# A change to a kernel

A Trainium2 kernel in raw Bass. Each change is traced through the code before it is run; then its result is given, and at the end why.

## The inputs

From the reference program:

~~~python
kernel_name = 'mk_conv_preact_d1_conv_nhwc256_90a124'
_drawn_inputs = setup_inputs
def setup_inputs(seed: int = 0):
    np.random.seed(seed)
    _w = jnp.asarray
    def _rec_inputs():
        import jax
        import jax.numpy as jnp
        _gk = jax.random.key(seed)
        x = -0.0003929 + 0.9999 * jax.random.normal(jax.random.fold_in(_gk, 1), (16, 64, 64, 256), jnp.float32)
        return x
    x = _rec_inputs()
    def _L0_conv_setup():
        import jax, jax.numpy as jnp
        import numpy as np
        B, H, W, C = (16, 64, 64, 256)
        key = jax.random.key(seed)
        k1, k2, k3 = jax.random.split(key, 3)
        x = jax.random.normal(k1, (B, H, W, C), dtype=jnp.float32)
        W_qkv = jax.random.normal(k2, (C, 3 * C), dtype=jnp.float32) / np.sqrt(C)
        W_out = jax.random.normal(k3, (C, C), dtype=jnp.float32) / np.sqrt(C)
        b_out = jnp.zeros((C,), dtype=jnp.float32)
        return {'x': x, 'W_qkv': W_qkv, 'W_out': W_out, 'b_out': b_out}
    _L0_conv_all = _L0_conv_setup()
    _L0_conv_in = {k: v for k, v in _L0_conv_all.items() if k in ('W_qkv', 'W_out', 'b_out', )}
    del _L0_conv_all
    return {
        "x": x,
        "L0_conv_W_qkv": _L0_conv_in["W_qkv"],
        "L0_conv_W_out": _L0_conv_in["W_out"],
        "L0_conv_b_out": _L0_conv_in["b_out"],
    }
def setup_inputs(seed=0):
    import zlib
    import numpy as np
    out = dict(_drawn_inputs(seed))
    spreads = {'L0_conv_b_out': (0.0, 0.1)}
    factors = {}
    for name, (base, spread) in spreads.items():
        noise = np.random.default_rng([zlib.crc32(name.encode()), seed]).standard_normal(out[name].shape)
        drawn = base * np.exp(spread * noise) if base else spread * noise
        out[name] = jnp.asarray(drawn.astype(out[name].dtype))
    for name, factor in factors.items():
        out[name] = (out[name] * factor).astype(out[name].dtype)
    return out
~~~

## The kernel

This version passes the check below.

~~~python
from contextlib import ExitStack
import concourse.bass as bass
from concourse import mybir
ALU = mybir.AluOpType
ACT = mybir.ActivationFunctionType
AX_X = mybir.AxisListType.X
F32 = mybir.dt.float32
F32R = mybir.dt.float32r
P = 128
GROUPS = 32
EPS = 1e-5
TILES = 4
CH = TILES * P
NCH = 8
HALF = NCH // 2
DOUBLED = (0, 1, 2)
EMIT_ORDER = (3, 4, 5, 6, 7, 0, 1, 2)
X_SLOTS = 4
E_SLOTS = 3
S_SLOTS = 4
O_SLOTS = 4
XS_AFTER = {0: (4, 8), 2: (8, 12), 3: (12, 16)}
def build(nc: bass.Bass, xt: bass.AP, xn: bass.AP, w: bass.AP, b_out: bass.AP, out: bass.AP):
    B, _, _, CB, _ = xt.shape
    C = CB * P
    GC = C // GROUPS
    assert CB == 2 and xt.shape[1] == NCH and P % GC == 0 and B % 4 == 0 and B >= 8
    xt_chunks = xt.rearrange("b j p c n -> (b j) p (c n)")
    xt_halves = xt.rearrange("b j p c n -> (b j) p c n")
    xn_chunks = xn.rearrange("b j p t c -> (b j) p (t c)")
    out_halves = out.rearrange("b j h p n -> (b j h) p n")
    with ExitStack() as ctx:
        def sb(name, shape, dt=F32):
            return ctx.enter_context(nc.sbuf_tensor(name, shape, dt))
        def psum(name, shape):
            return ctx.enter_context(nc.psum_tensor(name, shape, F32))
        def sem(name):
            return ctx.enter_context(nc.semaphore(name))
        XT = NCH + len(DOUBLED)
        xt_hi = sb("xt_hi", [P, XT, CB, CH], F32R)
        with nc.sbuf_tensor("xt_raw", [P, XT, CB, CH], F32) as xt_raw:
            pass
        xt_lo = sb("xt_lo", [P, XT, CB, CH], F32R)
        with nc.sbuf_tensor("e_raw", [P, NCH, TILES, C], F32) as e_raw:
            pass
        e_lo = sb("e_lo", [P, NCH, TILES, C], F32R)
        e_hi = sb("e_hi", [P, E_SLOTS, TILES, C], F32R)
        x_hi = sb("x_hi", [P, X_SLOTS, TILES, C + 2], F32R)
        with nc.sbuf_tensor("x_raw", [P, X_SLOTS, TILES, C], F32) as x_raw:
            pass
        x_lo = sb("x_lo", [P, X_SLOTS, TILES, C], F32R)
        xs = sb("xs", [P, S_SLOTS, CH])
        with nc.sbuf_tensor("w_setup", [P, 2, CB, C], F32) as w_setup:
            pass
        o_stage = sb("o_stage", [P, O_SLOTS, CH])
        wv_t, wo = w_setup[:, 0], w_setup[:, 1]
        wk = sb("wk", [P, CB, C])
        wk_hi = sb("wk_hi", [P, CB, C], F32R)
        wk_lo = sb("wk_lo", [P, CB, C], F32R)
        wq_t = sb("wq_t", [P, CB, C])
        wq_r = sb("wq_r", [P, CB, C])
        wvo = sb("wvo", [P, CB, C])
        wvo_r = sb("wvo_r", [P, CB, C])
        wq_sum = sb("wq_sum", [P, C])
        b_col = sb("b_col", [P, CB])
        neg_half = sb("neg_half", [P, CB])
        one_col = sb("one_col", [P, 1])
        zero_eye = sb("zero_eye", [P, 3 * P])
        ident = zero_eye[:, P:2 * P]
        eye = [zero_eye[:, P:3 * P], zero_eye[:, 0:2 * P]]
        grp = sb("grp", [P, P])
        mx = sb("mx", [P, 2 * C])
        acc = sb("acc", [P, CB, C])
        m_full = acc
        m_hi = sb("m_hi", [P, CB, C], F32R)
        with nc.sbuf_tensor("u_sb", [P, CB, C], F32) as u_sb:
            pass
        m_lo = sb("m_lo", [P, CB, C], F32R)
        bn = sb("bn", [P, CB, NCH, 6])
        mv = sb("mv", [P, CB, 2])
        dev = sb("dev", [P, CB])
        var2 = sb("var2", [P, CB])
        var_eps = sb("var_eps", [P, CB])
        neg_mean = sb("neg_mean", [P, 2, CB])
        rstd = sb("rstd", [P, 2, CB])
        m_blk = sb("m_blk", [P, 2, CB])
        wait_holder = sb("wait_holder", [P, 1])
        m_all = sb("m_all", [P, CB])
        dm = sb("dm", [P, 2, CB])
        alpha = sb("alpha", [P, 2, CB])
        z0 = sb("z0", [P, CB])
        z = sb("z", [P, CB])
        rz = sb("rz", [P, CB])
        b_mean = sb("b_mean", [P, CB])
        bias = sb("bias", [P, CB])
        ps_k = psum("ps_k", [P, 2, 2, 2 * C])
        ps_g0 = psum("ps_g0", [P, CB, CH])
        ps_e = psum("ps_e", [P, CB, CH])
        ps_g = (ps_g0, ps_e)
        wk_loaded = sem("wk_loaded")
        w_loaded = sem("w_loaded")
        xt_loaded = [sem(f"xt_loaded{j}") for j in range(NCH)]
        x_loaded = [sem(f"x_loaded{s}") for s in range(X_SLOTS)]
        xs_loaded = [sem(f"xs_loaded{s}") for s in range(S_SLOTS)]
        stored = [sem(f"stored{s}") for s in range(O_SLOTS)]
        filled = sem("filled")
        consts_ready = sem("consts_ready")
        setup_ps = sem("setup_ps")
        setup_sb = sem("setup_sb")
        bn_done = sem("bn_done")
        mv_ready = sem("mv_ready")
        mean_ps = sem("mean_ps")
        mean_read = sem("mean_read")
        var2_ready = sem("var2_ready")
        var_ps = sem("var_ps")
        var_eps_ready = sem("var_eps_ready")
        rstd_ready = sem("rstd_ready")
        wk_hi_ready = sem("wk_hi_ready")
        wk_ready = sem("wk_ready")
        wvo_r_ready = sem("wvo_r_ready")
        xt_hi_ready = sem("xt_hi_ready")
        xt_lo_ready = sem("xt_lo_ready")
        x_hi_ready = sem("x_hi_ready")
        x_lo_ready = sem("x_lo_ready")
        k_ps = sem("k_ps")
        k_out = sem("k_out")
        max_done = sem("max_done")
        t_ps = sem("t_ps")
        m_blk_ready = sem("m_blk_ready")
        bc_ps = sem("bc_ps")
        m_all_ready = sem("m_all_ready")
        dm_ready = sem("dm_ready")
        alpha_ready = sem("alpha_ready")
        sub_done = sem("sub_done")
        e_ready = sem("e_ready")
        e_hi_ready = sem("e_hi_ready")
        e_lo_ready = sem("e_lo_ready")
        g_ps = sem("g_ps")
        acc0_ready = sem("acc0_ready")
        z0_ready = sem("z0_ready")
        z_ready = sem("z_ready")
        rz_ready = sem("rz_ready")
        wq_r_ready = sem("wq_r_ready")
        acc_ready = sem("acc_ready")
        u_ps = sem("u_ps")
        u_ready = sem("u_ready")
        m_ps = sem("m_ps")
        m_hi_ready = sem("m_hi_ready")
        m_full_ready = sem("m_full_ready")
        m_lo_ready = sem("m_lo_ready")
        b_mean_ready = sem("b_mean_ready")
        bias_ps = sem("bias_ps")
        bias_ready = sem("bias_ready")
        e_ps = sem("e_ps")
        o_ready = sem("o_ready")
        def slot(j, parity):
            return NCH + DOUBLED.index(j) if parity and j in DOUBLED else j
        def images(engine, period):
            for b in range(B):
                period(b, b % 2, b < B - 1, b < B - 2)
        block = ctx.enter_context(nc.Block())
        @block.sync
        def _(sp):
            def row(ap, n):
                return ap[bass.ds(n, 1)].rearrange("a p n -> (a p) n")
            def load_xt(b, parity, j):
                sp.dma_start(xt_raw[:, slot(j, parity)].rearrange("p c n -> p (c n)"),
                             row(xt_chunks, b * NCH + j)).then_inc(xt_loaded[j], 16)
            def load_x(b, j):
                sp.dma_start(x_raw[:, j % X_SLOTS].rearrange("p t c -> p (t c)"),
                             row(xn_chunks, b * NCH + j)).then_inc(x_loaded[j % X_SLOTS], 16)
            def load_xs(b, q):
                src = xt_halves[bass.ds(b * NCH + q // CB, 1)][:, :, q % CB, :].rearrange("a p n -> (a p) n")
                sp.dma_start(xs[:, q % S_SLOTS, :], src).then_inc(xs_loaded[q % S_SLOTS], 16)
            def store(b, u, h):
                sp.wait_ge(o_ready, b * (CB * NCH) + CB * u + h + 1)
                q = CB * u + h
                sp.dma_start(row(out_halves, b * (NCH * CB) + EMIT_ORDER[u] * CB + h),
                             o_stage[:, q % O_SLOTS, :]).then_inc(stored[q % O_SLOTS], 16)
            for j in range(NCH):
                load_xt(0, 0, j)
            sp.dma_start(wk[:], w[:, 0]).then_inc(wk_loaded, 16)
            for i, to in enumerate((wq_t[:], wv_t, wo)):
                sp.dma_start(to, w[:, i + 1]).then_inc(w_loaded, 16)
            sp.dma_start(b_col[:], b_out).then_inc(w_loaded, 16)
            for j in range(X_SLOTS):
                load_x(0, j)
            for j in DOUBLED:
                sp.wait_ge(bn_done, CB * (j + 1))
                sp.wait_ge(xt_hi_ready, j + 1)
                load_xt(1, 1, j)
            for q in range(S_SLOTS):
                load_xs(1, q)
            for q in range(S_SLOTS, CB * NCH):
                sp.wait_ge(bn_done, NCH * CB + q - S_SLOTS + 1)
                load_xs(1, q)
            def period(b, parity, more, more2):
                for j in range(X_SLOTS, NCH):
                    sp.wait_ge(g_ps, b * NCH + (j - X_SLOTS + 1))
                    load_x(b, j)
                if more2:
                    for q in range(S_SLOTS):
                        sp.wait_ge(bn_done, b * (NCH * CB) + 2 * NCH * CB - S_SLOTS + q + 1)
                        load_xs(b + 2, q)
                if more:
                    for j in range(X_SLOTS):
                        sp.wait_ge(g_ps, b * NCH + (j + NCH - X_SLOTS + 1))
                        load_x(b + 1, j)
                for u, j in enumerate(EMIT_ORDER):
                    if more2 or (more and j not in DOUBLED):
                        sp.wait_ge(e_ps, b * (CB * NCH) + CB * u + CB)
                        if j in DOUBLED:
                            load_xt(b + 2, parity, j)
                        else:
                            load_xt(b + 1, 1 - parity, j)
                    for h in range(CB):
                        store(b, u, h)
                    if more2 and u in XS_AFTER:
                        for q in range(*XS_AFTER[u]):
                            sp.wait_ge(bn_done, b * (NCH * CB) + 2 * NCH * CB + q - S_SLOTS + 1)
                            load_xs(b + 2, q)
            images(sp, period)
            for s in stored:
                sp.wait_ge(s, 16 * B * NCH * CB // O_SLOTS)
        @block.gpsimd
        def _(pool):
            nc.gpsimd.memset(one_col[:], 1.0).then_inc(consts_ready, 1)
            nc.gpsimd.memset(neg_half[:], -0.5).then_inc(consts_ready, 1)
            nc.gpsimd.memset(x_hi[:].bitcast(F32)[:, :, :, C:C + 2], 1.0).then_inc(consts_ready, 1)
            nc.gpsimd.memset(zero_eye[:], 0.0).then_inc(filled, 1)
            pool.wait_ge(filled, 1)
            nc.gpsimd.affine_select(out=ident, in_=ident, compare_op=ALU.not_equal, fill=1.0, base=0,
                                    pattern=[[-1, P]], channel_multiplier=1).then_inc(consts_ready, 1)
            nc.gpsimd.memset(grp[:], 1.0 / GC).then_inc(filled, 1)
            pool.wait_ge(filled, 2)
            g3 = grp[:].rearrange("p (g i) -> p g i", i=GC)
            nc.gpsimd.affine_select(out=g3, in_=g3, compare_op=ALU.is_ge, fill=0.0, base=0,
                                    pattern=[[-GC, P // GC], [0, GC]], channel_multiplier=1).then_inc(filled, 1)
            pool.wait_ge(filled, 3)
            nc.gpsimd.affine_select(out=g3, in_=g3, compare_op=ALU.is_ge, fill=0.0, base=GC - 1,
                                    pattern=[[GC, P // GC], [0, GC]], channel_multiplier=-1).then_inc(consts_ready, 1)
            def xt_low(b, parity, j, first=False):
                pool.wait_ge(xt_hi_ready, b * NCH + (j + 1))
                if first:
                    pool.wait_ge(bn_done, CB * (j + 1))
                s = slot(j, parity)
                nc.gpsimd.tensor_tensor(xt_lo[:, s], xt_raw[:, s], xt_hi[:, s].bitcast(F32),
                                        ALU.subtract).then_inc(xt_lo_ready, 1)
            def x_low(b, j):
                pool.wait_ge(x_hi_ready, b * NCH + (j + 1))
                s = j % X_SLOTS
                nc.gpsimd.tensor_tensor(x_lo[:, s], x_raw[:, s], x_hi[:, s, :, 0:C].bitcast(F32),
                                        ALU.subtract).then_inc(x_lo_ready, 1)
            def rstd_of(b, parity):
                pool.wait_ge(var_eps_ready, b + 1)
                nc.gpsimd.tensor_tensor(rstd[:, parity], var_eps[:], neg_half[:], ALU.pow).then_inc(rstd_ready, 1)
            for j in range(5):
                xt_low(0, 0, j, first=True)
            rstd_of(0, 0)
            pool.wait_ge(wk_ready, 1)
            for j in range(5, NCH):
                xt_low(0, 0, j, first=True)
            for j in range(X_SLOTS):
                x_low(0, j)
            def period(b, parity, more, more2):
                n, np_ = b + 1, 1 - parity
                if more:
                    xt_low(n, np_, 0)
                    xt_low(n, np_, 1)
                for j in range(HALF, NCH):
                    x_low(b, j)
                    if j == HALF and more:
                        rstd_of(n, np_)
                if more:
                    pool.wait_ge(wk_ready, n + 1)
                    xt_low(n, np_, 2)
                    for j in range(X_SLOTS):
                        x_low(n, j)
                    for j in range(3, NCH):
                        xt_low(n, np_, j)
            images(pool, period)
        @block.tensor
        def _(pe):
            def k_mm(parity, j, t, ws, xs_, c, start, stop):
                return nc.tensor.matmul(ps_k[:, j % 2, t // 2, (t % 2) * C:(t % 2 + 1) * C],
                                        (xt_hi, xt_lo)[xs_][:, slot(j, parity), c, t * P:(t + 1) * P],
                                        (wk_hi, wk_lo)[ws][:, c, :],
                                        start=start, stop=stop, skip_group_check=True)
            def keys_high(b, parity, j, t0, t1):
                if t0 == 0:
                    pe.wait_ge(xt_hi_ready, b * NCH + (j + 1))
                    if j == 0:
                        pe.wait_ge(wk_ready, b + 1)
                    if j >= 2:
                        pe.wait_ge(max_done, b * (2 * NCH) + (2 * j - 2))
                for t in range(t0, t1):
                    for ws in (0, 1):
                        for c in range(CB):
                            k_mm(parity, j, t, ws, 0, c, t % 2 == 0 and ws == 0 and c == 0, False)
            def keys_low(b, parity, j, t0, t1):
                pe.wait_ge(xt_lo_ready, b * NCH + (j + 1))
                for t in range(t0, t1):
                    for c in range(CB):
                        last = k_mm(parity, j, t, 0, 1, c, False, c == CB - 1)
                    if t % 2 == 1:
                        last.then_inc(k_ps, 1)
            def keys(b, parity, j):
                keys_high(b, parity, j, 0, TILES)
                keys_low(b, parity, j, 0, TILES)
            def keys_tiles(b, parity, j, t0, t1):
                for t in range(t0, t1):
                    keys_high(b, parity, j, t, t + 1)
                    keys_low(b, parity, j, t, t + 1)
            def turn_max(b, blk):
                to = (ps_g0, ps_k[:, 0])[blk]
                pe.wait_ge(max_done, b * (2 * NCH) + (NCH * blk + NCH))
                for d in range(CB):
                    for h in range(2):
                        last = nc.tensor.transpose(to[:, 0, (2 * d + h) * P:(2 * d + h + 1) * P],
                                                   mx[:, h * C + d * P:h * C + (d + 1) * P], ident)
                last.then_inc(t_ps, 1)
            def spread_max(b, blk):
                to = (ps_g0, ps_k[:, 0])[blk]
                pe.wait_ge(m_blk_ready, b * 2 + (blk + 1))
                for d in range(CB):
                    last = nc.tensor.matmul(to[:, 1, d * P:(d + 1) * P],
                                            m_blk[:, blk, d:d + 1].broadcast_to([P, P]), ident,
                                            start=(d == 0), stop=True, skip_group_check=True)
                last.then_inc(bc_ps, 1)
            def stats_mean(b):
                pe.wait_ge(mv_ready, b + 1)
                nc.tensor.matmul(ps_k[:, 1, 0, 0:CB], grp[:], mv[:, :, 0], start=True, stop=True).then_inc(mean_ps, 1)
            def stats_var(b):
                pe.wait_ge(var2_ready, b + 1)
                nc.tensor.matmul(ps_k[:, 1, 1, 0:CB], grp[:], var2[:], start=True, stop=True).then_inc(var_ps, 1)
            def gather_high(b, j):
                pe.wait_ge(e_hi_ready, b * NCH + (j + 1))
                if j == 0:
                    pe.wait_ge(sub_done, b * NCH + HALF)
                if j == HALF and not (isinstance(b, int) and b == 0):
                    pe.wait_ge(o_ready, b * (CB * NCH))
                pe.wait_ge(x_lo_ready, b * NCH + (j + 1))
                for t in range(TILES):
                    for d in range(CB):
                        w_ = e_hi[:, j % E_SLOTS, t, d * P:(d + 1) * P]
                        nc.tensor.matmul(ps_g[j // HALF][:, d, 0:C + 2], w_, x_hi[:, j % X_SLOTS, t, :],
                                         start=(j % HALF == 0 and t == 0), stop=False, skip_group_check=True)
                        nc.tensor.matmul(ps_g[j // HALF][:, d, 0:C], w_, x_lo[:, j % X_SLOTS, t, :],
                                         start=False, stop=False, skip_group_check=True)
            def gather_low(b, j):
                pe.wait_ge(e_lo_ready, b * NCH + (j + 1))
                for t in range(TILES):
                    for d in range(CB):
                        last = nc.tensor.matmul(ps_g[j // HALF][:, d, 0:C + 2], e_lo[:, j, t, d * P:(d + 1) * P],
                                                x_hi[:, j % X_SLOTS, t, :], start=False,
                                                stop=(j % HALF == HALF - 1 and t == TILES - 1),
                                                skip_group_check=True)
                last.then_inc(g_ps, 1)
            def gather(b, j):
                gather_high(b, j)
                gather_low(b, j)
            def combine_u(b):
                pe.wait_ge(wq_r_ready, b * CB + CB)
                for c in range(CB):
                    for d in range(CB):
                        if c == 0:
                            pe.wait_ge(acc_ready, b * CB + (d + 1))
                        last = nc.tensor.matmul(ps_g0[:, c, 0:C], acc[:, d, c * P:(c + 1) * P], wq_r[:, d, :],
                                                start=(d == 0), stop=(d == CB - 1))
                    last.then_inc(u_ps, 1)
            def combine_m(b):
                pe.wait_ge(wvo_r_ready, b + 1)
                pe.wait_ge(u_ready, b + 1)
                for i in range(CB):
                    for c in range(CB):
                        last = nc.tensor.matmul(ps_g0[:, i, 0:C], u_sb[:, c, i * P:(i + 1) * P], wvo_r[:, c, :],
                                                start=(c == 0), stop=(c == CB - 1))
                    last.then_inc(m_ps, 1)
            def bias_sum(b, parity):
                pe.wait_ge(m_full_ready, b + 1)
                for h in range(CB):
                    for c in range(CB):
                        last = nc.tensor.matmul(ps_g0[:, 0, h:h + 1], m_full[:, c, h * P:(h + 1) * P],
                                                neg_mean[:, parity, c:c + 1], start=(h == 0 and c == 0),
                                                stop=(c == CB - 1), skip_group_check=True)
                last.then_inc(bias_ps, 1)
            def emit_high(b, parity, u, h):
                if u > 0:
                    pe.wait_ge(o_ready, b * (CB * NCH) + (CB * (u - 1) + h + 1))
                elif h == 0:
                    pe.wait_ge(m_hi_ready, b + 1)
                s = slot(EMIT_ORDER[u], parity)
                for n, x_ in enumerate((xt_hi, xt_lo)):
                    for c in range(CB):
                        nc.tensor.matmul(ps_e[:, h, :], m_hi[:, c, h * P:(h + 1) * P], x_[:, s, c, :],
                                         start=(n == 0 and c == 0), stop=False, skip_group_check=True)
            def emit_low(b, parity, u, h):
                if u == 0 and h == 0:
                    pe.wait_ge(m_lo_ready, b + 1)
                s = slot(EMIT_ORDER[u], parity)
                for c in range(CB):
                    last = nc.tensor.matmul(ps_e[:, h, :], m_lo[:, c, h * P:(h + 1) * P], xt_hi[:, s, c, :],
                                            start=False, stop=(c == CB - 1), skip_group_check=True)
                last.then_inc(e_ps, 1)
            def emit(b, parity, u):
                for h in range(CB):
                    emit_high(b, parity, u, h)
                    emit_low(b, parity, u, h)
            pe.wait_ge(consts_ready, 5)
            stats_mean(0)
            stats_var(0)
            keys(0, 0, 0)
            keys(0, 0, 1)
            pe.wait_ge(w_loaded, 64)
            for c in range(CB):
                for e in range(CB):
                    last = nc.tensor.matmul(ps_g0[:, c, 0:C], wv_t[:, e, c * P:(c + 1) * P], wo[:, e, :],
                                            start=(e == 0), stop=(e == CB - 1))
            last.then_inc(setup_ps, 1)
            for d in range(CB):
                last = nc.tensor.matmul(ps_e[:, 0, 0:C], one_col[:].broadcast_to([P, P]), wq_t[:, d, :], start=(d == 0), stop=(d == CB - 1))
            last.then_inc(setup_ps, 1)
            for j in range(2, NCH):
                keys(0, 0, j)
                if j == 4:
                    pe.wait_ge(setup_sb, 2)
                    turn_max(0, 0)
                elif j == 5:
                    spread_max(0, 0)
            def period(b, parity, more, more2):
                n, np_ = b + 1, 1 - parity
                gather_high(b, 0)
                turn_max(b, 1)
                if more:
                    stats_mean(n)
                gather_low(b, 0)
                gather_high(b, 1)
                spread_max(b, 1)
                if more:
                    stats_var(n)
                gather_low(b, 1)
                for j in range(2, NCH):
                    gather(b, j)
                if more:
                    keys_tiles(n, np_, 0, 0, 4)
                combine_u(b)
                if more:
                    keys_tiles(n, np_, 1, 0, 2)
                combine_m(b)
                if more:
                    keys_tiles(n, np_, 1, 2, 4)
                emit_high(b, parity, 0, 0)
                bias_sum(b, parity)
                emit_low(b, parity, 0, 0)
                emit_high(b, parity, 0, 1)
                emit_low(b, parity, 0, 1)
                if more:
                    keys(n, np_, 2)
                emit(b, parity, 1)
                for u in range(2, NCH):
                    emit(b, parity, u)
                    if more:
                        if u == 3:
                            turn_max(n, 0)
                        if u < NCH - 1:
                            keys(n, np_, u + 1)
                        if u == 3:
                            spread_max(n, 0)
            images(pe, period)
        @block.scalar
        def _(act):
            def xt_high(b, parity, j):
                act.wait_ge(xt_loaded[j], b * 16 + 16)
                s = slot(j, parity)
                nc.scalar.activation(xt_hi[:, s], xt_raw[:, s], ACT.Copy).then_inc(xt_hi_ready, 1)
            def x_high(b, j):
                act.wait_ge(x_loaded[j % X_SLOTS], b * 32 + 16 * (j // X_SLOTS) + 16)
                s = j % X_SLOTS
                nc.scalar.activation(x_hi[:, s, :, 0:C], x_raw[:, s], ACT.Copy).then_inc(x_hi_ready, 1)
            def keys_out(b, j, h):
                act.wait_ge(k_ps, b * (2 * NCH) + (2 * j + h + 1))
                nc.scalar.activation(e_raw[:, j, 2 * h:2 * h + 2, :].rearrange("p t c -> p (t c)"),
                                     ps_k[:, j % 2, h, :], ACT.Copy).then_inc(k_out, 1)
            def exps(b, j):
                act.wait_ge(sub_done, b * NCH + (j + 1))
                if j >= E_SLOTS:
                    act.wait_ge(g_ps, b * NCH + (j - E_SLOTS + 1))
                nc.scalar.activation(e_hi[:, j % E_SLOTS], e_raw[:, j], ACT.Exp).then_inc(e_hi_ready, 1)
                nc.scalar.activation(e_raw[:, j], e_raw[:, j], ACT.Exp).then_inc(e_ready, 1)
            def scales(b):
                act.wait_ge(dm_ready, b + 1)
                nc.scalar.activation(alpha[:], dm[:], ACT.Exp).then_inc(alpha_ready, 1)
            def wvo_scaled(b, parity):
                act.wait_ge(rstd_ready, b + 1)
                for c in range(CB):
                    last = nc.scalar.activation(wvo_r[:, c, :], wvo[:, c, :], ACT.Copy,
                                                scale=rstd[:, parity, c:c + 1])
                last.then_inc(wvo_r_ready, 1)
            def wk_high(b, parity):
                act.wait_ge(rstd_ready, b + 1)
                for c in range(CB):
                    last = nc.scalar.activation(wk_hi[:, c, :], wk[:, c, :], ACT.Copy, scale=rstd[:, parity, c:c + 1])
                last.then_inc(wk_hi_ready, 1)
            def wq_scaled(b):
                act.wait_ge(rz_ready, b + 1)
                for d in range(CB):
                    nc.scalar.activation(wq_r[:, d, :], wq_t[:, d, :], ACT.Copy,
                                         scale=rz[:, d:d + 1]).then_inc(wq_r_ready, 1)
            def emit(b, u):
                for h in range(CB):
                    act.wait_ge(e_ps, b * (CB * NCH) + (CB * u + h + 1))
                    if u == 0 and h == 0:
                        act.wait_ge(bias_ready, b + 1)
                    q = CB * u + h
                    if not (isinstance(b, int) and b == 0 and q < O_SLOTS):
                        act.wait_ge(stored[q % O_SLOTS], b * (16 * NCH * CB // O_SLOTS) + 16 * (q // O_SLOTS))
                    nc.scalar.activation(o_stage[:, q % O_SLOTS, :], ps_e[:, h, :], ACT.Identity,
                                         bias=bias[:, h:h + 1]).then_inc(o_ready, 1)
            for j in range(NCH):
                xt_high(0, 0, j)
            act.wait_ge(wk_loaded, 16)
            wk_high(0, 0)
            act.wait_ge(consts_ready, 5)
            for j in range(X_SLOTS):
                x_high(0, j)
                keys_out(0, j, 0)
                keys_out(0, j, 1)
                if j == 1:
                    act.wait_ge(setup_ps, 1)
                    nc.scalar.activation(wvo[:], ps_g0[:, :, 0:C], ACT.Copy).then_inc(setup_sb, 1)
                    act.wait_ge(setup_ps, 2)
                    nc.scalar.activation(wq_sum[:], ps_e[:, 0, 0:C], ACT.Copy).then_inc(setup_sb, 1)
            act.wait_ge(setup_sb, 2)
            for j in range(4, NCH):
                keys_out(0, j, 0)
                keys_out(0, j, 1)
                if j >= 5:
                    exps(0, j - 5)
            def period(b, parity, more, more2):
                n, np_ = b + 1, 1 - parity
                if more:
                    xt_high(n, np_, 0)
                exps(b, 3)
                if more:
                    xt_high(n, np_, 1)
                x_high(b, 4)
                scales(b)
                exps(b, 4)
                if more:
                    xt_high(n, np_, 2)
                for j in range(5, NCH):
                    x_high(b, j)
                    exps(b, j)
                if more:
                    wk_high(n, np_)
                wvo_scaled(b, parity)
                def both_out(j):
                    if more:
                        keys_out(n, j, 0)
                        keys_out(n, j, 1)
                wq_scaled(b)
                if more:
                    keys_out(n, 0, 0)
                    x_high(n, 0)
                    keys_out(n, 0, 1)
                    x_high(n, 1)
                    keys_out(n, 1, 0)
                    x_high(n, 2)
                    keys_out(n, 1, 1)
                    x_high(n, 3)
                emit(b, 0)
                both_out(2)
                emit(b, 1)
                if more:
                    xt_high(n, np_, 3)
                emit(b, 2)
                both_out(3)
                if more:
                    xt_high(n, np_, 4)
                emit(b, 3)
                if more:
                    xt_high(n, np_, 5)
                both_out(4)
                if more:
                    exps(n, 0)
                emit(b, 4)
                if more:
                    xt_high(n, np_, 6)
                both_out(5)
                if more:
                    exps(n, 1)
                emit(b, 5)
                if more:
                    xt_high(n, np_, 7)
                both_out(6)
                emit(b, 6)
                if more:
                    exps(n, 2)
                both_out(7)
                emit(b, 7)
            images(act, period)
        @block.vector
        def _(dve):
            def bn_first(j):
                dve.wait_ge(xt_loaded[j], 16)
                for c in range(CB):
                    nc.vector.bn_stats(bn[:, c, j, :], xt_raw[:, j, c, :]).then_inc(bn_done, 1)
            def bn_half(b, q):
                dve.wait_ge(xs_loaded[q % S_SLOTS], b * (16 * NCH * CB // S_SLOTS) - 16 * NCH * CB // S_SLOTS
                            + 16 * (q // S_SLOTS) + 16)
                if q == 0:
                    dve.wait_ge(mv_ready, b)
                nc.vector.bn_stats(bn[:, q % CB, q // CB, :], xs[:, q % S_SLOTS, :]).then_inc(bn_done, 1)
            def bn_sum(b):
                dve.wait_ge(bn_done, b * (NCH * CB) + NCH * CB)
                nc.vector.memset(wait_holder[:], 0.0)
                for c in range(CB):
                    last = nc.vector.bn_aggr(mv[:, c, :], bn[:, c, :, :].rearrange("p k s -> p (k s)"))
                last.then_inc(mv_ready, 1)
            def mean_of(b, parity):
                dve.wait_ge(mean_ps, b + 1)
                nc.vector.tensor_tensor(dev[:], mv[:, :, 0], ps_k[:, 1, 0, 0:CB], ALU.subtract)
                nc.vector.tensor_scalar(neg_mean[:, parity, :], ps_k[:, 1, 0, 0:CB], -1.0, None,
                                        ALU.mult).then_inc(mean_read, 1)
                dve.wait_ge(mean_read, b + 1)
                for c in range(CB):
                    last = nc.vector.tensor_scalar(var2[:, c:c + 1], dev[:, c:c + 1], dev[:, c:c + 1], mv[:, c, 1:2],
                                                   ALU.mult, ALU.add)
                last.then_inc(var2_ready, 1)
            def var_of(b):
                dve.wait_ge(var_ps, b + 1)
                nc.vector.tensor_scalar(var_eps[:], ps_k[:, 1, 1, 0:CB], EPS, None, ALU.add).then_inc(var_eps_ready, 1)
            def wk_low(b, parity):
                dve.wait_ge(wk_hi_ready, b + 1)
                for c in range(CB):
                    last = nc.vector.scalar_tensor_tensor(out=wk_lo[:, c, :], in0=wk[:, c, :],
                                                          scalar=rstd[:, parity, c:c + 1],
                                                          in1=wk_hi[:, c, :].bitcast(F32),
                                                          op0=ALU.mult, op1=ALU.subtract)
                last.then_inc(wk_ready, 1)
            def key_max(b, j, h):
                dve.wait_ge(k_out, b * (2 * NCH) + (2 * j + h + 1))
                if j % HALF == 0 and h == 0:
                    if j or not (isinstance(b, int) and b == 0):
                        dve.wait_ge(t_ps, b * 2 + j // HALF)
                    nc.vector.tensor_copy(mx[:], ps_k[:, j % 2, h, :]).then_inc(max_done, 1)
                    return
                dve.wait_ge(max_done, b * (2 * NCH) + (2 * j + h))
                nc.vector.tensor_tensor(mx[:], ps_k[:, j % 2, h, :], mx[:], ALU.max).then_inc(max_done, 1)
            def key_maxes(b, j):
                key_max(b, j, 0)
                key_max(b, j, 1)
            def block_max(b, blk):
                src = (ps_g0, ps_k[:, 0])[blk]
                dve.wait_ge(t_ps, b * 2 + (blk + 1))
                nc.vector.tensor_reduce(m_blk[:, blk, :], src[:, 0, :].rearrange("p (d n) -> p d n", d=CB),
                                        AX_X, ALU.max).then_inc(m_blk_ready, 1)
            def block_scales(b):
                dve.wait_ge(m_blk_ready, b * 2 + 2)
                nc.vector.tensor_reduce(m_all[:], m_blk[:].rearrange("p k d -> p d k"), AX_X,
                                        ALU.max).then_inc(m_all_ready, 1)
                dve.wait_ge(m_all_ready, b + 1)
                nc.vector.tensor_tensor(dm[:], m_blk[:], m_all[:].unsqueeze(1).broadcast_to([P, 2, CB]),
                                        ALU.subtract).then_inc(dm_ready, 1)
            def shift(b, j):
                blk = j // HALF
                src = (ps_g0, ps_k[:, 0])[blk]
                if j % HALF == 0:
                    dve.wait_ge(bc_ps, b * 2 + (blk + 1))
                nc.vector.tensor_tensor(e_raw[:, j], e_raw[:, j],
                                        src[:, 1, 0:C].unsqueeze(1).broadcast_to([P, TILES, C]),
                                        ALU.subtract).then_inc(sub_done, 1)
            def e_low(b, j):
                dve.wait_ge(e_ready, b * NCH + (j + 1))
                nc.vector.tensor_tensor(e_lo[:, j], e_raw[:, j], e_hi[:, j % E_SLOTS].bitcast(F32),
                                        ALU.subtract).then_inc(e_lo_ready, 1)
            def take_first(b):
                dve.wait_ge(g_ps, b * NCH + HALF)
                dve.wait_ge(alpha_ready, b + 1)
                nc.vector.tensor_tensor(z0[:], ps_g0[:, :, C], alpha[:, 0, :], ALU.mult).then_inc(z0_ready, 1)
                for d in range(CB):
                    last = nc.vector.tensor_scalar(acc[:, d, :], ps_g0[:, d, 0:C], alpha[:, 0, d:d + 1], None, ALU.mult)
                last.then_inc(acc0_ready, 1)
            def take_second(b):
                dve.wait_ge(g_ps, b * NCH + NCH)
                dve.wait_ge(z0_ready, b + 1)
                for d in range(CB):
                    last = nc.vector.scalar_tensor_tensor(out=z[:, d:d + 1], in0=ps_e[:, d, C:C + 1],
                                                          scalar=alpha[:, 1, d:d + 1], in1=z0[:, d:d + 1],
                                                          op0=ALU.mult, op1=ALU.add)
                last.then_inc(z_ready, 1)
                dve.wait_ge(z_ready, b + 1)
                nc.vector.reciprocal(rz[:], z[:]).then_inc(rz_ready, 1)
                dve.wait_ge(acc0_ready, b + 1)
                for d in range(CB):
                    nc.vector.scalar_tensor_tensor(out=acc[:, d, :], in0=ps_e[:, d, 0:C], scalar=alpha[:, 1, d:d + 1],
                                                   in1=acc[:, d, :], op0=ALU.mult, op1=ALU.add).then_inc(acc_ready, 1)
            def mean_bias(b, parity):
                nc.vector.tensor_tensor(b_mean[:], b_col[:], neg_mean[:, parity, :],
                                        ALU.subtract).then_inc(b_mean_ready, 1)
            def take_u(b, parity):
                for c in range(CB):
                    dve.wait_ge(u_ps, b * CB + (c + 1))
                    last = nc.vector.scalar_tensor_tensor(out=u_sb[:, c, :], in0=wq_sum[:],
                                                          scalar=neg_mean[:, parity, c:c + 1], in1=ps_g0[:, c, 0:C],
                                                          op0=ALU.mult, op1=ALU.add)
                last.then_inc(u_ready, 1)
            def take_m(b, parity):
                for i in range(CB):
                    dve.wait_ge(m_ps, b * CB + (i + 1))
                    last = nc.vector.scalar_tensor_tensor(out=m_hi[:, i, :], in0=ps_g0[:, i, 0:C],
                                                          scalar=rstd[:, parity, i:i + 1], in1=eye[i],
                                                          op0=ALU.mult, op1=ALU.add)
                last.then_inc(m_hi_ready, 1)
                for i in range(CB):
                    last = nc.vector.scalar_tensor_tensor(out=m_full[:, i, :], in0=ps_g0[:, i, 0:C],
                                                          scalar=rstd[:, parity, i:i + 1], in1=eye[i],
                                                          op0=ALU.mult, op1=ALU.add)
                last.then_inc(m_full_ready, 1)
                dve.wait_ge(m_hi_ready, b + 1)
                dve.wait_ge(m_full_ready, b + 1)
                nc.vector.tensor_tensor(m_lo[:], m_full[:], m_hi[:].bitcast(F32), ALU.subtract).then_inc(m_lo_ready, 1)
            def bias_of(b):
                dve.wait_ge(bias_ps, b + 1)
                dve.wait_ge(b_mean_ready, b + 1)
                if not (isinstance(b, int) and b == 0):
                    dve.wait_ge(o_ready, b * (CB * NCH))
                nc.vector.tensor_tensor(bias[:], ps_g0[:, 0, 0:CB], b_mean[:], ALU.add).then_inc(bias_ready, 1)
            for j in range(NCH):
                bn_first(j)
            bn_sum(0)
            mean_of(0, 0)
            var_of(0)
            wk_low(0, 0)
            for j in range(HALF):
                key_maxes(0, j)
                for q in range(2 * j, 2 * j + 2):
                    bn_half(1, q)
            for q in range(8, 12):
                bn_half(1, q)
            block_max(0, 0)
            key_maxes(0, 4)
            for q in range(12, 14):
                bn_half(1, q)
            shift(0, 0)
            key_maxes(0, 5)
            shift(0, 1)
            for q in range(14, 16):
                bn_half(1, q)
            shift(0, 2)
            key_maxes(0, 6)
            e_low(0, 0)
            shift(0, 3)
            key_maxes(0, 7)
            e_low(0, 1)
            bn_sum(1)
            e_low(0, 2)
            def period(b, parity, more, more2):
                n, np_ = b + 1, 1 - parity
                def bn_halves(q0, q1):
                    if more2:
                        for q in range(q0, q1):
                            bn_half(b + 2, q)
                block_max(b, 1)
                if more:
                    mean_of(n, np_)
                block_scales(b)
                mean_bias(b, parity)
                shift(b, 4)
                e_low(b, 3)
                if more:
                    var_of(n)
                shift(b, 5)
                e_low(b, 4)
                take_first(b)
                shift(b, 6)
                e_low(b, 5)
                shift(b, 7)
                e_low(b, 6)
                e_low(b, 7)
                if more:
                    wk_low(n, np_)
                take_second(b)
                if more:
                    key_max(n, 0, 0)
                take_u(b, parity)
                if more:
                    key_max(n, 0, 1)
                take_m(b, parity)
                bias_of(b)
                if not more:
                    return
                key_maxes(n, 1)
                bn_halves(0, 4)
                key_maxes(n, 2)
                bn_halves(4, 8)
                key_maxes(n, 3)
                block_max(n, 0)
                bn_halves(8, 12)
                shift(n, 0)
                key_maxes(n, 4)
                shift(n, 1)
                e_low(n, 0)
                bn_halves(12, 14)
                shift(n, 2)
                key_maxes(n, 5)
                e_low(n, 1)
                bn_halves(14, 16)
                shift(n, 3)
                key_maxes(n, 6)
                if more2:
                    bn_sum(b + 2)
                key_maxes(n, 7)
                e_low(n, 2)
            images(dve, period)
def kernel(**inputs):
    import numpy as np
    import concourse.bacc as bacc
    from concourse.bass_utils import run_bass_kernel_spmd
    x = np.asarray(inputs["x"])
    B, H, W, C = x.shape
    CB = C // P
    xt = np.ascontiguousarray(x.reshape(B, NCH, CH, CB, P).transpose(0, 1, 4, 3, 2))
    xn = np.ascontiguousarray(x.reshape(B, NCH, TILES, P, C).transpose(0, 1, 3, 2, 4))
    w_qkv, w_out = np.asarray(inputs["L0_conv_W_qkv"]), np.asarray(inputs["L0_conv_W_out"])
    parts = (w_qkv[:, C:2 * C], w_qkv[:, 0:C].T, w_qkv[:, 2 * C:3 * C].T, w_out)
    w = np.ascontiguousarray(np.stack([a.reshape(CB, P, C).transpose(1, 0, 2) for a in parts], axis=1))
    b_out = np.ascontiguousarray(np.asarray(inputs["L0_conv_b_out"]).reshape(CB, P).T)
    nc = bacc.Bacc("TRN2", target_bir_lowering=False, num_devices=1)
    arrays, args = {}, []
    for name, a in (("xt", xt), ("xn", xn), ("w", w), ("b_out", b_out)):
        arrays[f"in_{name}_dram"] = a
        args.append(nc.dram_tensor(f"in_{name}_dram", a.shape, mybir.dt.from_np(a.dtype), kind="ExternalInput").ap())
    o = nc.dram_tensor("out_0_dram", (B, NCH, CB, P, CH), F32, kind="ExternalOutput").ap()
    build(nc, *args, o)
    r = run_bass_kernel_spmd(nc, [arrays], core_ids=[0])
    got = np.asarray(r.results[0]["out_0_dram"]).reshape(B, NCH, CB, P, CH)
    return np.ascontiguousarray(got.transpose(0, 1, 4, 2, 3)).reshape(B, H, W, C)
~~~

## The check

Each version is built for the chip and then run in the instruction-level simulator with its race detector on. The run must end, and the outputs must be finite and agree with the reference within bounds. A version can fail by a data race, a semaphore race, a deadlock, NaN or inf, wrong values, a read of memory that it has not written, or a refusal by the build. The simulator fills memory that was never written with NaN and refuses most reads of bytes that still belong to an earlier tile.

## Change 1, to the kernel above

~~~diff
--- before.py
+++ after.py
@@ -99,6 +99,7 @@
         ps_g = (ps_g0, ps_e)
         wk_loaded = sem("wk_loaded")
         w_loaded = sem("w_loaded")
+        b_loaded = sem("b_loaded")
         xt_loaded = [sem(f"xt_loaded{j}") for j in range(NCH)]
         x_loaded = [sem(f"x_loaded{s}") for s in range(X_SLOTS)]
         xs_loaded = [sem(f"xs_loaded{s}") for s in range(S_SLOTS)]
@@ -180,9 +181,9 @@
             for j in range(NCH):
                 load_xt(0, 0, j)
             sp.dma_start(wk[:], w[:, 0]).then_inc(wk_loaded, 16)
-            for i, to in enumerate((wq_t[:], wv_t, wo)):
-                sp.dma_start(to, w[:, i + 1]).then_inc(w_loaded, 16)
-            sp.dma_start(b_col[:], b_out).then_inc(w_loaded, 16)
+            for i, to in ((2, wv_t), (3, wo), (1, wq_t[:])):
+                sp.dma_start(to, w[:, i]).then_inc(w_loaded, 16)
+            sp.dma_start(b_col[:], b_out).then_inc(b_loaded, 16)
             for j in range(X_SLOTS):
                 load_x(0, j)
             for j in DOUBLED:
@@ -266,13 +267,15 @@
                 n, np_ = b + 1, 1 - parity
                 if more:
                     xt_low(n, np_, 0)
-                    xt_low(n, np_, 1)
+                    if b:
+                        rstd_of(n, np_)
                 for j in range(HALF, NCH):
                     x_low(b, j)
-                    if j == HALF and more:
+                if more:
+                    if not b:
                         rstd_of(n, np_)
-                if more:
                     pool.wait_ge(wk_ready, n + 1)
+                    xt_low(n, np_, 1)
                     xt_low(n, np_, 2)
                     for j in range(X_SLOTS):
                         x_low(n, j)
@@ -409,38 +412,43 @@
             pe.wait_ge(consts_ready, 5)
             stats_mean(0)
             stats_var(0)
-            keys(0, 0, 0)
-            keys(0, 0, 1)
-            pe.wait_ge(w_loaded, 64)
+            pe.wait_ge(w_loaded, 32)
             for c in range(CB):
                 for e in range(CB):
                     last = nc.tensor.matmul(ps_g0[:, c, 0:C], wv_t[:, e, c * P:(c + 1) * P], wo[:, e, :],
                                             start=(e == 0), stop=(e == CB - 1))
             last.then_inc(setup_ps, 1)
+            for j in range(HALF):
+                keys(0, 0, j)
+            pe.wait_ge(w_loaded, 48)
             for d in range(CB):
-                last = nc.tensor.matmul(ps_e[:, 0, 0:C], one_col[:].broadcast_to([P, P]), wq_t[:, d, :], start=(d == 0), stop=(d == CB - 1))
+                last = nc.tensor.matmul(ps_e[:, 0, 0:C], one_col[:].broadcast_to([P, P]), wq_t[:, d, :],
+                                        start=(d == 0), stop=(d == CB - 1))
             last.then_inc(setup_ps, 1)
-            for j in range(2, NCH):
+            pe.wait_ge(setup_sb, 1)
+            turn_max(0, 0)
+            keys(0, 0, 4)
+            spread_max(0, 0)
+            for j in range(5, NCH):
                 keys(0, 0, j)
-                if j == 4:
-                    pe.wait_ge(setup_sb, 2)
-                    turn_max(0, 0)
-                elif j == 5:
-                    spread_max(0, 0)
             def period(b, parity, more, more2):
                 n, np_ = b + 1, 1 - parity
                 gather_high(b, 0)
                 turn_max(b, 1)
-                if more:
+                if more and b:
                     stats_mean(n)
                 gather_low(b, 0)
                 gather_high(b, 1)
                 spread_max(b, 1)
-                if more:
+                if more and b:
                     stats_var(n)
                 gather_low(b, 1)
                 for j in range(2, NCH):
                     gather(b, j)
+                    if j == 5 and not b:
+                        stats_mean(1)
+                    if j == 6 and not b:
+                        stats_var(1)
                 if more:
                     keys_tiles(n, np_, 0, 0, 4)
                 combine_u(b)
@@ -521,16 +529,14 @@
             act.wait_ge(wk_loaded, 16)
             wk_high(0, 0)
             act.wait_ge(consts_ready, 5)
+            act.wait_ge(setup_ps, 1)
+            nc.scalar.activation(wvo[:], ps_g0[:, :, 0:C], ACT.Copy).then_inc(setup_sb, 1)
             for j in range(X_SLOTS):
                 x_high(0, j)
                 keys_out(0, j, 0)
                 keys_out(0, j, 1)
-                if j == 1:
-                    act.wait_ge(setup_ps, 1)
-                    nc.scalar.activation(wvo[:], ps_g0[:, :, 0:C], ACT.Copy).then_inc(setup_sb, 1)
-                    act.wait_ge(setup_ps, 2)
-                    nc.scalar.activation(wq_sum[:], ps_e[:, 0, 0:C], ACT.Copy).then_inc(setup_sb, 1)
-            act.wait_ge(setup_sb, 2)
+            act.wait_ge(setup_ps, 2)
+            nc.scalar.activation(wq_sum[:], ps_e[:, 0, 0:C], ACT.Copy).then_inc(setup_sb, 1)
             for j in range(4, NCH):
                 keys_out(0, j, 0)
                 keys_out(0, j, 1)
@@ -696,6 +702,8 @@
                     nc.vector.scalar_tensor_tensor(out=acc[:, d, :], in0=ps_e[:, d, 0:C], scalar=alpha[:, 1, d:d + 1],
                                                    in1=acc[:, d, :], op0=ALU.mult, op1=ALU.add).then_inc(acc_ready, 1)
             def mean_bias(b, parity):
+                if b == 0:
+                    dve.wait_ge(b_loaded, 16)
                 nc.vector.tensor_tensor(b_mean[:], b_col[:], neg_mean[:, parity, :],
                                         ALU.subtract).then_inc(b_mean_ready, 1)
             def take_u(b, parity):
@@ -732,29 +740,26 @@
             mean_of(0, 0)
             var_of(0)
             wk_low(0, 0)
-            for j in range(HALF):
+            for j in range(HALF - 1):
                 key_maxes(0, j)
                 for q in range(2 * j, 2 * j + 2):
                     bn_half(1, q)
-            for q in range(8, 12):
-                bn_half(1, q)
+            key_maxes(0, 3)
             block_max(0, 0)
             key_maxes(0, 4)
-            for q in range(12, 14):
+            for q in range(6, 8):
                 bn_half(1, q)
             shift(0, 0)
             key_maxes(0, 5)
-            shift(0, 1)
-            for q in range(14, 16):
-                bn_half(1, q)
-            shift(0, 2)
+            for j in range(1, HALF):
+                shift(0, j)
             key_maxes(0, 6)
             e_low(0, 0)
-            shift(0, 3)
             key_maxes(0, 7)
             e_low(0, 1)
-            bn_sum(1)
             e_low(0, 2)
+            for q in range(8, 10):
+                bn_half(1, q)
             def period(b, parity, more, more2):
                 n, np_ = b + 1, 1 - parity
                 def bn_halves(q0, q1):
@@ -762,21 +767,34 @@
                         for q in range(q0, q1):
                             bn_half(b + 2, q)
                 block_max(b, 1)
-                if more:
+                if more and b:
                     mean_of(n, np_)
                 block_scales(b)
                 mean_bias(b, parity)
                 shift(b, 4)
+                if more and b:
+                    var_of(n)
                 e_low(b, 3)
-                if more:
-                    var_of(n)
                 shift(b, 5)
+                if not b:
+                    for q in range(10, 12):
+                        bn_half(1, q)
                 e_low(b, 4)
                 take_first(b)
                 shift(b, 6)
+                if not b:
+                    for q in range(12, 14):
+                        bn_half(1, q)
                 e_low(b, 5)
                 shift(b, 7)
+                if not b:
+                    for q in range(14, 16):
+                        bn_half(1, q)
+                    bn_sum(1)
+                    mean_of(1, 1)
                 e_low(b, 6)
+                if not b:
+                    var_of(1)
                 e_low(b, 7)
                 if more:
                     wk_low(n, np_)
~~~

### Trace

1. Hunks, in order.
 - New semaphore `b_loaded`.
 - Sync: weights load in order `wv_t`, `wo`, `wq_t` on `w_loaded` (total 48); `b_col` moves to `b_loaded`.
 - GpSimd: `rstd_of` moves (before the `x_low` loop for b≥1, after it for b=0); `xt_low(n, np_, 1)` moves behind `wk_ready`.
 - TensorE: the `wvo` product (`ps_g0`) moves ahead of the keys behind `w_loaded` 32; the `wq_t` column sum (`ps_e`) follows keys 0-3 behind 48; `turn_max(0,0)` waits `setup_sb` 1, not 2; image 1's `stats_mean`/`stats_var` move after gathers 5 and 6.
 - ScalarE: the `wvo` copy moves before the key copies, `wq_sum` after chunk 3; `act.wait_ge(setup_sb, 2)` is gone.
 - VectorE: `mean_bias` waits `b_loaded`; `bn_half(1, 10..15)`, `bn_sum(1)`, `mean_of(1,1)` and `var_of(1)` move into period 0; `var_of` moves up for b≥1.

2. Weight loads. Sync issues three DMAs back to back with no wait between them, each `.then_inc(w_loaded, 16)`. TensorE then does `pe.wait_ge(w_loaded, 32)` and reads `wv_t` and `wo`. Can 32 be reached without both of those having landed? The three totals are 16, 32 and 48 only if the DMAs finish strictly in turn. The Trainium skill, "DMA: Bandwidth & Descriptors", says that a DMA's 16 counts come from engines finishing independently, that completion is not FIFO per issuing engine, and that two DMAs in flight on one semaphore can fill each other's counts. So `wv_t` 16 + `wo` 10 + `wq_t` 6 meets 32 with six shares of `wo` still outstanding.

3. Does anything else order `wo` before that product? TensorE's earlier waits are `consts_ready` 5, `mv_ready` 1 and `var2_ready` 1. None of these follows from the `wo` DMA. `stats_var` depends on `xt_loaded` through the bn chain, a different set of DMAs. Sync does not hold `wq_t` until `wo` lands. The old text waited 64 of 64, which only all four completions can meet. The new wait takes 32 of 48, which different increments can meet. Nothing closes this question.

4. The 48 wait is the full total, so `wq_t` is safe there. `wait_ge(b_loaded, 16)` is met by one DMA only and precedes the sole read of `b_col`; that replacement holds.

5. Removed `setup_sb` 2 on TensorE: it guarded the read of `ps_e` by the `wq_sum` copy. The next writer of `ps_e` is `gather_high(0, 4)`, behind `e_hi_ready` 5. ScalarE posts that count after the `wq_sum` copy on its strict FIFO, so the read precedes the write. `turn_max(0,0)` needs only the `wvo` copy out of `ps_g0`, which is the first `setup_sb` increment.

6. Removed self-wait on ScalarE: `wvo` is written and later read by `wvo_scaled(0)`. Is its completion known by then? `exps(0,0)` waits `sub_done` 1, from `shift(0,0)` behind `bc_ps` 1, from `spread_max(0,0)`, after TensorE's `setup_sb` 1. The chain returns to ScalarE before `wvo_scaled`. `wq_sum` reaches VectorE through `wq_r_ready` and `u_ps`.

7. Startup order. ScalarE waits `setup_ps` 1 before any key copy; TensorE posts it before any key, so there is no cycle. Keys 2 and 3 need `max_done` 2 and 4, from chunks 0 and 1. `turn_max(0,0)` needs 8, given by `key_maxes` 0-3. `spread_max` needs `m_blk_ready` 1 from `block_max`, which VectorE runs before `key_maxes(0,4)`. Keys 7 needs `max_done` 12, after `key_maxes(0,5)`.

8. Moved bn work against Sync's queue. Sync's prologue ends with q=15 waiting `bn_done` 28, that is `bn_half(1, 11)`, now in period 0 after `shift(0,5)`. Before it VectorE needs `e_low(0,3)`: `e_ready` 4, from `exps(0,3)`, which ScalarE runs before `x_high(0,4)`. That exp needs `g_ps` 1, obtainable from x chunks 0-3. So Sync leaves the prologue without needing `load_x(0,4)` first. Its next block, `load_xs(2,0..3)`, wants 29 to 32, that is `bn_half(1,12..15)`; `e_low(0,5)` ahead of the last pair needs x chunk 5 at most, already issued. Progress holds.

9. Image 1 statistics. VectorE runs e_low 5, shift 7, bn_sum, mean_of, e_low 6, var_of. TensorE runs gather 5, `stats_mean(1)`, gather 6, `stats_var(1)`. Gather 5 needs `e_lo_ready` 6 (met), `mean_of` needs `mean_ps` 2, gather 6 needs `e_lo_ready` 7 (after `mean_of`), `var_of` needs `var_ps` 2. The order is acyclic. `ps_k[:, 1]` is free because `mv_ready` 2 follows `key_maxes(0,7)`, and `shift` reads `ps_k[:, 0]`, another bank.

10. GpSimd. For b=0, `rstd_of(1)` follows `x_low(0,7)`, which gathers need, so it blocks nothing. For b≥1, `rstd_of(n)` before `x_low(b,4)` waits `var_of(n)`, which needs `stats_var(n)` after `gather_high(b,1)`; that uses `x_lo` chunks 0-1, made in the previous period. `rstd[:, np_]` was last read in period b-1 by ScalarE and VectorE; `xt_hi_ready` and `var_eps_ready` order both. `xt_low` keeps order 0,1,2 so its counts stay true.

11. Weighing. The reordered statistics, bn counts and PSUM reuse all close. The partial wait `pe.wait_ge(w_loaded, 32)` stays open: three unordered DMAs feed it and any mix can satisfy it. It is met very early, and it is ambiguous by construction, whatever the timing. The unordered read of `wo` (a data race) is its consequence; ranked first is the wait itself. The remaining doubt is whether the checker treats same-queue DMAs as ordered. Forecast: a semaphore race on `w_loaded`.

Verdict before the run: it fails with a semaphore race (chance of passing: 22 in 100).

### Result

The version failed with a semaphore race.

~~~text
SemaphoreRace: PE (I-2143) waits for semaphore $101 w_loaded >= 32, which can be met by SP (I-61) (incremented it to 16), SP (I-62) (incremented it to 32) and also by SP (I-62) (incremented it to 32), SP (I-63) (incremented it to 48): on hardware the wait may pass after either.
~~~

## Trying a fix

Step 2 found it: PE's `w_loaded >= 32` can count SP I-63, the `wq_t` load (to 48), in place of part of I-62, the `wo` load. The wait needs a semaphore fed only by `wv_t` and `wo`; moving `wq_t` off preserves the order.

~~~diff
--- before.py
+++ after.py
@@ -100,4 +100,5 @@
         wk_loaded = sem("wk_loaded")
         w_loaded = sem("w_loaded")
+        wq_loaded = sem("wq_loaded")
         b_loaded = sem("b_loaded")
         xt_loaded = [sem(f"xt_loaded{j}") for j in range(NCH)]
@@ -182,6 +183,7 @@
                 load_xt(0, 0, j)
             sp.dma_start(wk[:], w[:, 0]).then_inc(wk_loaded, 16)
-            for i, to in ((2, wv_t), (3, wo), (1, wq_t[:])):
+            for i, to in ((2, wv_t), (3, wo)):
                 sp.dma_start(to, w[:, i]).then_inc(w_loaded, 16)
+            sp.dma_start(wq_t[:], w[:, 1]).then_inc(wq_loaded, 16)
             sp.dma_start(b_col[:], b_out).then_inc(b_loaded, 16)
             for j in range(X_SLOTS):
@@ -421,5 +423,5 @@
             for j in range(HALF):
                 keys(0, 0, j)
-            pe.wait_ge(w_loaded, 48)
+            pe.wait_ge(wq_loaded, 16)
             for d in range(CB):
                 last = nc.tensor.matmul(ps_e[:, 0, 0:C], one_col[:].broadcast_to([P, P]), wq_t[:, d, :],
~~~

`w_loaded` now totals 32, so its wait needs both `wv_t` and `wo` complete; `wq_loaded` totals 16 and is fed by one DMA. ScalarE's later reads of `wq_t` still follow TensorE's wait through the gathers and `rz_ready`. One semaphore is added, with no new wait cycle. The remaining risk is a second fault in the moved statistics or the removed `setup_sb` waits, whose chains appear closed. Chance of passing: 88 in 100.

The patched version passed the check.

The run confirms that separate counts close the race and that the moved statistics and removed `setup_sb` waits pass the check; the patched version was not run on a chip. The patch cures the fault, gives up only one more semaphore, and keeps the early product. The try names only the case in which part of the `wo` load, I-62, is missing. The message's second case is I-62 with I-63, which leaves out I-61, the `wv_t` load, so either operand of the product may be the one that has not landed.

## Why change 1 failed

The Trainium skill's page "DMA: Bandwidth & Descriptors" decides it: completion is not FIFO per issuing engine, and DMAs in flight on one semaphore can fill each other's counts. Before the change `pe.wait_ge(w_loaded, 64)` asked for the whole total of four DMAs; the changed wait asks for 32 of the 48 that three DMAs add, and nothing orders the `wq_t` load after that wait or after the other two loads. By the same page a chip could be harmed too: the product could read weights that have not landed, and `wvo` would be wrong (not run).

The trace in hindsight. The forecast before the first run was right. Step 2 decided it, with step 3 ruling out any other ordering; its example 16 + 10 + 6 = 32 recounts correctly.

Two steps are partly false. Step 1 lists `mean_of(1,1)` and `var_of(1)` among the work that moves into period 0, but the kernel before the change already ran both in period 0, as `mean_of(n, np_)` and `var_of(n)`; they only move later within it. Step 8 says "Its next block, `load_xs(2,0..3)`, wants 29 to 32": the waits are right, but the next block after the prologue is the `load_x(b, j)` loop, which waits `g_ps` 1 to 4. Its conclusion about x chunk 5 still stands.

The first result settles step 11's open doubt for this wait: the checker does not treat the increments of these three DMAs on `w_loaded`, though issued by one engine, as landing in order. It did not test steps 5 to 10, since its message reports only the early wait. The patched version keeps the reordering that those steps traced and passes, which agrees with their conclusions that it neither races nor stops.

To carry over. When a change turns a wait for the full total of several DMAs on one semaphore into a wait for part of it, check whether other DMAs in flight on that semaphore can supply the count; issue order on one engine does not exclude them.
